# A change to a kernel

A Trainium2 kernel in raw Bass. Each change is traced through the code before it is run; then its result is given, and at the end why.

## The inputs

From the reference program:

~~~python
kernel_name = 'mk_recurrent_d2_jaxref_r8_2af2d1'
~~~

The reference program's inputs, by name, type and shape:

~~~text
L0_attn_x: float32 [8, 512, 128]
L0_attn_Wq: float32 [128, 128]
L0_attn_bq: float32 [128]
L0_attn_Wk: float32 [128, 128]
L0_attn_bk: float32 [128]
L0_attn_Wv: float32 [128, 128]
L0_attn_bv: float32 [128]
L0_attn_Wp: float32 [128, 128]
L0_attn_bp: float32 [128]
L0_ffn_gate_w: float32 [128, 8]
L0_ffn_w_gate: float32 [8, 128, 256]
L0_ffn_w_up: float32 [8, 128, 256]
L0_ffn_w_down: float32 [8, 256, 128]
L0_ffn_ws_gate: float32 [128, 256]
L0_ffn_ws_up: float32 [128, 256]
L0_ffn_ws_down: float32 [256, 128]
L1_attn_Wq: float32 [256, 128]
L1_attn_Wk: float32 [256, 128]
L1_attn_Wv: float32 [128, 128]
L1_attn_Wo: float32 [128, 128]
L1_ffn_cn_w1: float32 [128, 128]
L1_ffn_cn_b1: float32 [128]
L1_ffn_cn_w2: float32 [128, 64]
L1_ffn_cn_b2: float32 [64]
L1_ffn_cn_w3: float32 [64, 32]
L1_ffn_cn_b3: float32 [32]
L1_ffn_cn_w4: float32 [32, 1]
L1_ffn_cn_b4: float32 [1]
L1_ffn_gc_w1: float32 [128, 64]
L1_ffn_gc_b1: float32 [64]
L1_ffn_gc_w2: float32 [64, 32]
L1_ffn_gc_b2: float32 [32]
L1_ffn_gc_w3: float32 [32, 1]
L1_ffn_gc_b3: float32 [1]
L1_ffn_adaptive_range: float32 [1]
~~~

## The kernel

This version passes the check below. Parts that the changes do not touch are left out, as marked.

~~~python
from contextlib import ExitStack
import numpy as np
import concourse.bass as bass
from concourse import mybir
F32 = mybir.dt.float32
BF16 = mybir.dt.bfloat16
F32R = mybir.dt.float32r
U32 = mybir.dt.uint32
I32 = mybir.dt.int32
ALU = mybir.AluOpType
ACT = mybir.ActivationFunctionType
AX_X = mybir.AxisListType.X
P = 128
C = 128
B, T = 8, 512
TT = T // P
NT = B * TT
H, DH = 16, 8
DQ1 = 16
GH = 4
NG = H // GH
STRIP = P // GH
NCOMP = C + H
STEPS = NG * TT
PAIRS = ((0, 0), (0, 1), (1, 0), (1, 1), (0, 2), (2, 0))
KROWS = 96
HALVES = ((0, 0), (0, 1), (1, 0))
HROWS = DH * len(HALVES)
# ... lines 29 to 44 left out
def wait(engine, semaphore, count):
    if isinstance(count, int) and count <= 0:
        return
    engine.wait_ge(semaphore, count)
def shape_constants():
# ... lines 50 to 53 left out
    for g in range(NG):
        for j in range(GH):
            h, at = GH * g + j, STRIP * j + (DH + 1) * (g % 2)
# ... lines 57 to 60 left out
    for j in range(GH):
        for c in range(NG):
            h, at = GH * j + c, STRIP * j + (DH + 1) * (c % 2)
# ... lines 64 to 66 left out
    sign = np.ones((P, 1), np.float32)
# ... lines 68 to 77 left out
def build_program(nc, io):
    with ExitStack() as whole:
        def keep(name, shape, dt=F32):
            return whole.enter_context(nc.sbuf_tensor(name, shape, dt))
        S = {}
        S["bank"] = [whole.enter_context(nc.psum_tensor(f"bank{i}", [P, T], F32)) for i in range(2)]
        S["quad"] = whole.enter_context(nc.psum_tensor("quad", [P, 4, T], F32))
# ... lines 85 to 115 left out
        S["spread"] = [nc.dram_tensor(f"spread{i}", (2, GH, NG, STRIP, T), F32).ap() for i in range(2)]
# ... lines 117 to 121 left out
def attention0(nc, io, S):
    scale = DH ** -0.5
    with ExitStack() as ctx:
        def sb(name, shape, dt=F32):
            return ctx.enter_context(nc.sbuf_tensor("a0_" + name, shape, dt))
        def sem(name):
            return ctx.enter_context(nc.semaphore("a0_" + name))
        full = [sb(f"full{i}", [P, T]) for i in range(2)]
        parts = [sb(f"parts{i}", [P, 2, T], F32R) for i in range(2)]
        qs, ks = ([S[name][i // 2][:, 8 * (i % 2):8 * (i % 2) + 8, :].rearrange("p h t -> p (h t)").bitcast(F32)
# ... lines 132 to 137 left out
        nparts = sb("nparts", [DQ1, 2, P], F32R)
# ... lines 139 to 144 left out
        top, total, inv, lead, top0, top1, norm = (sb(n, [P, NT]) for n in ("top", "total", "inv", "lead", "top0", "top1", "norm"))
        second_w, place = sb("second_w", [P, NT]), sb("place", [P, NT])
        HALF = NT // 2
        before = [sb(f"before{i}", [P, HALF + NT, E]) for i in range(2)]
        used, full_units, first_unit, last_unit = sb("used", [P, E, MOST]), *(sb(n, [P, E]) for n in ("full_units", "first_unit", "last_unit"))
        earlier, passed, expert = sb("earlier", [P, E, E]), sb("passed", [P, ROOM, E - 1]), sb("expert", [P, ROOM])
        slot = [sb(f"slot{k}", [P, NT], I32) for k in range(TOPK)]
        padded, packed = sem("padded"), sem("packed")
        placed, first_in, second_set, second_in = sem("placed"), sem("first_in"), sem("second_set"), sem("second_in")
        w, sign, diff, binary, weights = (probs[:, n, :].rearrange("p (n c) -> p n c", n=4) for n in range(5))
        w1 = probs[:, 5:7, :].rearrange("p n t -> p (n t)").rearrange("p (n c) -> p n c", c=C)
        alpha = sb("alpha", [P, 8])
        biases, laid = sb("biases", [1, 2, C]), sb("laid", [1, 2, C])
        laid_out = sem("laid_out")
        loaded, loaded_vp, loaded1 = sem("wqk_loaded"), sem("wvp_loaded"), sem("w1_loaded")
        ident_in, small = sem("ident_in"), sem("small_loaded")
        signed, summed, meaned, differed = sem("signed"), sem("summed"), sem("meaned"), sem("differed")
        rebuilt, multiplied = sem("rebuilt"), sem("multiplied")
        qk_bias_mm, qk_bias = sem("qk_bias_mm"), sem("qk_bias")
# ... lines 164 to 175 stand in the diff
        n_high = sem("n_high")
        av_mm, o_read = sem("av_mm"), sem("o_read")
        bias_mm, bias_done = sem("bias_mm"), sem("bias_done")
        zeroed, filled = sem("zeroed"), sem("filled")
        rec = sem("rec")
# ... lines 181 to 186 left out
        QUADS = B * NG
        LAST = QUADS * TT
        AHEAD = 8
        STACK = 16 * 2
        WRITES = 16 * 2 * len(HALVES)
        ROWS = 16 * 2 * GH
# ... lines 193 to 195 left out
            return (3, 7) if b == 0 else (9, 11)
        def values_at(b):
            return 11 if b == 0 else 13
        units = []
# ... lines 200 to 205 stand in the diff
                units.append(("gather", s // 16 - 1, GATHER_AT.index(s % 16)))
            if s >= 16 and s % 16 == PROJECT_AT:
                units.append(("proj", s // 16 - 1, 0))
            if s == COUNT_AT:
# ... lines 210 to 221 stand in the diff
            cols += [("s", s, j) for j in range(GH)]
            if t == TURN_AT and b >= 1:
                cols.append(("y", b - 1, 0))
            if t in qk_at(b) and b + LEAD < B:
                cols.append(("qk", b + LEAD, qk_at(b).index(t)))
            if t == values_at(b) and b + 1 < B:
                cols.append(("v", b + 1, 0))
        cols.append(("y", B - 1, 0))
        col_no = {u: n for n, u in enumerate(cols)}
# ... lines 231 to 234 left out
        def tiles(c):
            return slice(TT * c, TT * (c + 1))
        @block.sync
        def _(sp):
            def spread(b, op):
# ... lines 240 to 245 stand in the diff
                wait(sp, written, WRITES * (b + 1))
                if b == 0:
# ... lines 248 to 260 stand in the diff
                          .then_inc(rows_in[quad % 2], 16)
            def load_net(name, source, times):
                dst, a = S["net"][name], io["L1_ffn_" + source]
                for n in range(times):
                    rows = a.shape[0]
                    sp.dma_start(dst[rows * n:rows * (n + 1), :], a).then_inc(S["net_in"], 16)
            def load_bias(k, source, times):
                a = io["L1_ffn_" + source].rearrange("(c o) -> c o", o=1)
                for n in range(times):
                    rows = a.shape[0]
                    sp.dma_start(S["net"]["bias"][rows * n:rows * (n + 1), k:k + 1], a).then_inc(S["net_in"], 16)
# ... lines 272 to 284 left out
            sp.dma_start(S["bp"][:, :], io["L0_attn_bp"].rearrange("(o c) -> o c", o=1).broadcast_to([P, C])).then_inc(small, 16)
            wait(sp, ones_set, 2)
            for spread_ in S["spread"]:
                for op in range(2):
                    sp.dma_start(spread_[op, :, NG - 1].rearrange("r m t -> m r t"), yn[:, :, :].rearrange("p t c -> p (t c)"))\
                      .then_inc(ones_in, 16)
            for c in range(3, B):
                load_x(c)
# ... lines 293 to 301 stand in the diff
                    sp.dma_start(w1[:, 2 * n + k, :], src).then_inc(loaded1, 16)
# ... lines 303 to 308 stand in the diff
                        max_rows(NG * b + 2 + c)
                    if c == 2 and b + LEAD < B:
                        spread(b + LEAD, 0)
                        spread(b + LEAD, 1)
                    if c == 3 and b + LEAD < B:
                        stack(b + LEAD)
# ... lines 315 to 317 left out
            for k, (source, times) in enumerate((("cn_b1", 1), ("cn_b2", 2), ("cn_b3", 4))):
# ... lines 319 to 321 left out
            for k, source in ((3, "cn_b4"), (6, "gc_b3"), (7, "adaptive_range")):
                sp.dma_start(S["net"]["bias"][:, k:k + 1], io["L1_ffn_" + source].rearrange("(o c) -> o c", o=1).broadcast_to([P, 1]))\
                  .then_inc(S["net_in"], 16)
        @block.gpsimd
        def _(pool):
            def split_one(b, op, done):
                f, pt = full[op], parts[op]
                wait(pool, col_free, col_no["qk", b, op] + 1)
                if b >= 1:
                    wait(pool, written, WRITES * b)
# ... lines 332 to 342 stand in the diff
                pool.memset(va[i][:, :, :, :].bitcast(U32), 0).then_inc(zeroed, 1)
                pool.memset(nmax[i][:, :], 0.0)
                pool.memset(before[i][:, 0:HALF, :], 0.0)
                pool.wait_ge(zeroed, i + 1)
                pool.memset(va[i][:, :, 0::2, DH:DH + 1], 1.0)
                pool.memset(va[i][:, :, 1::2, 2 * DH + 1:2 * DH + 2], 1.0).then_inc(filled, 1)
            pool.wait_ge(ident_in, 48)
# ... lines 350 to 361 stand in the diff
                pads = io["shape_constants"][:, CONST_COLS + PAIR_COLS:]
                pool.dma_start(S["sorted"][P * PADS * m:P * PADS * (m + 1), :].rearrange("(p n) c -> p (n c)", p=P), pads).then_inc(padded, 16)
            def pack_weights(n):
                if n < 2:
# ... lines 366 to 372 left out
            def sort_rows(k, t, done):
                pool.indirect_dma_start(S["sorted"], bass.IndirectOffsetOnAxis(ap=slot[k][:, t:t + 1], axis=0),
                                        S["rows"][:, t, :], None).then_inc(done, 16)
# ... lines 376 to 378 left out
            for s in range(LAST):
# ... lines 380 to 389 left out
                if s >= SORT_STEP and k < TOPK:
                    if k == 0 and n == 0:
                        pool.wait_ge(scaled, B)
# ... lines 393 to 395 left out
                    if k == 1 and n == 0:
                        pool.wait_ge(first_in, 16 * NT)
# ... lines 398 to 404 left out
            pool.wait_ge(second_in, 16 * NT)
        @block.tensor
        def _(pe):
            def q_k(b, op):
                n = col_no["qk", b, op]
                wait(pe, col_free, max(n - 2, col_no["x", b, 0] + 1))
                pe.matmul(col_bank(n)[:, :], wT[:, op * C:(op + 1) * C], S["xnT"][:, T * b:T * (b + 1)], start=True, stop=True)\
                  .then_inc(col_mm, 1)
# ... lines 413 to 419 left out
            def gates(h):
                n = col_no["gates", h, 0]
                wait(pe, small, 48)
                wait(pe, col_free, max(n - 2, col_no["x", GH * h + GH - 1, 0] + 1))
                for j in range(GH):
                    c = GH * h + j
                    last = pe.matmul(col_bank(n)[STRIP * j:STRIP * (j + 1), :], S["gate"][:, :], S["xnT"][:, T * c:T * (c + 1)],
                                     start=True, stop=True, skip_group_check=True)
                last.then_inc(col_mm, 1)
            def logits():
                n = row_no["logits", 0, 0]
                wait(pe, row_free, n - 1)
                wait(pe, col_free, col_no["gates", 1, 0] + 1)
# ... lines 433 to 436 left out
            def output_bias():
                wait(pe, small, 48)
                wait(pe, col_free, col_no["w", 1, 0] + 1)
                pe.matmul(S["quad"][:, 2, 0:C], S["bv"][:, 0:1].broadcast_to([C, P]), wT[:, 3 * C:4 * C],
                          start=True, stop=True).then_inc(bias_mm, 1)
            def maxima(m, i):
# ... lines 443 to 449 stand in the diff
                    r = 2 * (1 - i) + k
                    at = slice(STRIP * r, STRIP * r + HROWS)
                    last = pe.matmul(row_slot(n)[:, k, :], qs[b % 4][at, c, qt * P:(qt + 1) * P].bitcast(F32R),
                                     ks[b % 4][at, c, :].bitcast(F32R), start=True, stop=True)
                last.then_inc(row_mm, 1)
            def turn(quad):
                n = row_no["turn", quad, 0]
                wait(pe, row_free, max(n - 1, row_no["max", TT * quad + TT - 1, 1] + 1))
                pe.transpose(row_slot(n)[:, 0, 0:P], nmax[quad % 2][:, :], S["ident"]).then_inc(row_mm, 1)
            def score(s, j):
                n = col_no["s", s, j]
                quad, kt = s // TT, s % TT
                b, c = quad // NG, quad % NG
                if kt == 0 and j == 0:
                    wait(pe, rows_in[quad % 2], ROWS * (quad // 2 + 1))
                wait(pe, col_free, n - 2)
                at = slice(STRIP * j, STRIP * j + HROWS + 2)
                pe.matmul(col_bank(n)[:, :], ks[b % 4][at, c, kt * P:(kt + 1) * P].bitcast(F32R),
                          qs[b % 4][at, c, :].bitcast(F32R), start=True, stop=True).then_inc(col_mm, 1)
            def weigh(s, part):
                b, c, kt = s // 16, s % 16 // TT, s % TT
                if part == 0:
                    wait(pe, col_free, col_no["s", s, GH - 1] + 1)
                    if kt == 0 and c % 2 == 0:
                        wait(pe, o_read, 2 * b + c // 2)
                at = slice(T // 2 * part, T // 2 * (part + 1))
# ... lines 476 to 481 left out
            def gather(b, u):
                n = row_no["gather", b, u]
                wait(pe, row_free, n - 1)
# ... lines 485 to 493 left out
            def turn_y(b):
                n = col_no["y", b, 0]
                wait(pe, col_free, n - 2)
                wait(pe, row_free, row_no["gather", b, 1] + 1)
# ... lines 498 to 500 left out
            def project(b):
                n = row_no["proj", b, 0]
                wait(pe, row_free, n - 1)
# ... lines 504 to 508 left out
            def count():
                n = row_no["count", 0, 0]
                pe.wait_ge(route_step, 18)
                wait(pe, row_free, n - 1)
                chosen = both[:, :, :].rearrange("p t e -> p (t e)")
                pe.matmul(row_slot(n)[:, 0, 0:NT * E], S["tri"], chosen, start=True, stop=True)
                pe.matmul(row_slot(n)[:, 1, 0:NT * E], S["ones"], chosen, start=True, stop=True).then_inc(row_mm, 1)
            def turn_w(k):
                n = col_no["w", k, 0]
                pe.wait_ge(multiplied, k + 1)
# ... lines 519 to 522 left out
            def turn_x(c):
                n = col_no["x", c, 0]
                pe.wait_ge(scaled, c + 1)
                wait(pe, col_free, n - 2)
                for t in range(TT):
                    last = pe.transpose(col_bank(n)[:, t * P:(t + 1) * P], x[:, TT * c + t, :], S["ident"])
                last.then_inc(col_mm, 1)
            def turn_w1(k):
                n = col_no["w1", k, 0]
                pe.wait_ge(loaded1, 16 * 6)
                wait(pe, col_free, n - 2)
                for i in range(4 - 2 * k):
                    last = pe.transpose(col_bank(n)[:, i * P:(i + 1) * P], w1[:, 4 * k + i, :], S["ident"])
                last.then_inc(col_mm, 1)
            pe.wait_ge(ident_in, 48)
            turn_w(0)
            pe.wait_ge(laid_out, 2)
# ... lines 540 to 543 left out
            turn_x(0)
            q_k(0, 0)
            q_k(0, 1)
            turn_x(1)
            turn_w(1)
            q_k(1, 0)
            q_k(1, 1)
# ... lines 551 to 587 stand in the diff
                score(s, 1)
                if s + AHEAD < LAST:
                    maxima(s + AHEAD, 0)
                if s >= 1:
                    weigh(s - 1, 0)
                score(s, 2)
                score(s, 3)
                if s + AHEAD < LAST:
                    maxima(s + AHEAD, 1)
# ... lines 597 to 600 left out
                if t in qk_at(b) and b + LEAD < B:
                    q_k(b + LEAD, qk_at(b).index(t))
# ... lines 603 to 619 left out
        def _(act):
            def read_qk(b, op):
# ... lines 622 to 627 left out
                act.activation(full[op][:, :], col_bank(n)[:, :], ACT.Identity, bias=S["bqk"][:, op:op + 1]).then_inc(col_free, 1)
            def read_v(b):
# ... lines 630 to 635 left out
                act.activation(va[b % 2][:, :, 1::2, DH + 1:2 * DH + 1], got[:, :, 1::2, :], ACT.Copy).then_inc(col_free, 1)
            def exps(s):
                for j in range(GH):
# ... lines 639 to 642 left out
                    act.activation(probs[:, (GH * s + j) % 8, :], col_bank(n)[:, :], ACT.Exp, scale=scale).then_inc(col_free, 1)
            def read_o(b, half):
                wait(act, av_mm, 16 * b + 8 * half + 8)
                if b >= 2 and half == 0:
                    wait(act, row_mm, row_no["gather", b - 2, 1] + 1)
                act.activation(osb[b % 2][:, half, :], av[:, :], ACT.Copy).then_inc(o_read, 1)
            def read_y(b):
                n = col_no["y", b, 0]
                wait(act, col_mm, n + 1)
                if b >= 1:
                    wait(act, row_mm, row_no["proj", b - 1, 0] + 1)
                act.activation(yT[:, :], col_bank(n)[:, :], ACT.Copy).then_inc(col_free, 1)
            def root(c):
                act.wait_ge(varied, c + 1)
                act.activation(std[:, tiles(c)], vare[:, tiles(c)], ACT.Sqrt).then_inc(rooted, 1)
            def store(c):
# ... lines 659 to 664 stand in the diff
                act.activation(by_expert[:, h, :], col_bank(n)[:, :], ACT.Copy).then_inc(col_free, 1)
            act.dma_start(S["x"][:, 0:TT, :], io["L0_attn_x"].rearrange("b (t p) c -> b p t c", p=P)[0]).then_inc(S["x_loaded"][0], 16)
            act.dma_start(w[:, 2, :], io["L0_attn_Wv"]).then_inc(loaded_vp, 16)
            act.dma_start(w[:, 3, :], io["L0_attn_Wp"]).then_inc(loaded_vp, 16)
            act.wait_ge(loaded, 32)
            act.activation(sign[:, 0:2, :], w[:, 0:2, :], ACT.Sign).then_inc(signed, 1)
            act.wait_ge(loaded_vp, 32)
            act.activation(sign[:, 2:4, :], w[:, 2:4, :], ACT.Sign).then_inc(signed, 1)
            root(0)
            n = col_no["w", 0, 0]
            act.wait_ge(col_mm, n + 1)
            for op in range(2):
                last = act.activation(wT[:, op * C:(op + 1) * C].rearrange("p (d c r) -> p r c d", d=DH, c=NG),
                                      col_bank(n)[:, op * C:(op + 1) * C].rearrange("p (r c d) -> p r c d", r=GH, c=NG), ACT.Copy)
            last.then_inc(col_free, 1)
# ... lines 680 to 702 stand in the diff
            read_qk(2, 1)
            for k in range(2):
                n = col_no["w1", k, 0]
                act.wait_ge(col_mm, n + 1)
                act.activation(S["w1T"][:, T * k:T + 2 * P * k], col_bank(n)[:, 0:T - 2 * P * k], ACT.Copy).then_inc(col_free, 1)
            for s in range(LAST):
# ... lines 709 to 726 left out
        def _(dve):
            def measure(c):
                dve.wait_ge(S["x_loaded"][c], 16)
                for t in range(TT * c, TT * (c + 1)):
                    last = dve.bn_stats(out=stats[:, t, :], in_=x[:, t, :])
                last.then_inc(measured, 1)
                dve.wait_ge(measured, c + 1)
                for t in range(TT * c, TT * (c + 1)):
                    last = dve.bn_aggr(out=mean_var[:, t, :], in_=stats[:, t, :])
                last.then_inc(joined, 1)
                dve.wait_ge(joined, c + 1)
                dve.tensor_scalar(vare[:, tiles(c)], mean_var[:, tiles(c), 1], EPS_LN, None, ALU.add).then_inc(varied, 1)
            def invert(c):
                dve.wait_ge(rooted, c + 1)
                dve.reciprocal(rstd[:, tiles(c)], std[:, tiles(c)]).then_inc(inverted, 1)
            def scale(c):
                dve.wait_ge(inverted, c + 1)
                for t in range(TT * c, TT * (c + 1)):
# ... lines 745 to 796 stand in the diff
                quad, qt = m // TT, m % TT
                at = 2 * TT * (1 - i) + qt
                wait(dve, row_mm, n + 1)
                dve.tensor_reduce(nmax[quad % 2][:, at:at + 2 * TT:TT], row_slot(n)[:, :, :], AX_X, ALU.max, negate=True)\
                   .then_inc(row_free, 1)
            def split_max(quad):
                n = row_no["turn", quad, 0]
                wait(dve, row_mm, n + 1)
                if quad >= 1:
                    wait(dve, rows_in[(quad - 1) % 2], ROWS * ((quad - 1) // 2 + 1))
                m = row_slot(n)[0:DQ1, 0, 0:P]
                dve.tensor_copy(nparts[:, 0, :], m).then_inc(n_high, 1)
                wait(dve, n_high, quad + 1)
                dve.tensor_tensor(nparts[:, 1, :], m, nparts[:, 0, :], ALU.subtract).then_inc(row_free, 1)
            def divide(b, u):
                n = row_no["gather", b, u]
# ... lines 813 to 818 left out
                dve.tensor_tensor(yn[:, 2 * u:2 * u + 2, :].rearrange("p k (h d) -> p k h d", d=DH),
                                  m[:, :, 0:C].rearrange("p k (h d) -> p k h d", d=DH),
                                  rden[:, u, :, :, None].broadcast_to([P, 2, H, DH]), ALU.mult).then_inc(row_free, 1)
            def read_s(b):
                n = row_no["proj", b, 0]
                wait(dve, row_mm, n + 1)
                dve.tensor_tensor(S["s"][:, TT * b:TT * (b + 1), :], row_slot(n)[:, 0, :].rearrange("p (t c) -> p t c", t=TT),
                                  S["bp"][:, None, :].broadcast_to([P, TT, C]), ALU.add).then_inc(row_free, 1)
            def over(a):
                return a[:, :, None].broadcast_to([P, NT, E])
            def read_logits():
                n = row_no["logits", 0, 0]
                wait(dve, row_mm, n + 1)
                for h, (done, by) in enumerate(((route_step, 1), (row_free, 1))):
                    dve.tensor_copy(prob[:, HALF * h:HALF * (h + 1), :].rearrange("p (j m) e -> p j m e", j=GH),
                                    row_slot(n)[:, h, :].rearrange("p (m j q) -> p j m q", m=TT, j=GH)[:, :, :, 0:E]).then_inc(done, by)
            rev = S["rev"].rearrange("p (o e) -> p o e", o=1).broadcast_to([P, NT, E])
            def choose(n):
                if n == 2:
                    dve.wait_ge(route_step, 1)
                    wait(dve, row_free, row_no["logits", 0, 0] + 1)
                    dve.tensor_reduce(top[:, :], prob[:, :, :], AX_X, ALU.max).then_inc(route_step, 1)
                elif n == 3:
                    dve.wait_ge(route_step, 2)
                    dve.tensor_tensor(shifted[:, :, :], prob[:, :, :], over(top), ALU.subtract).then_inc(route_step, 1)
                elif n == 4:
                    dve.wait_ge(r_exponents, 1)
                    dve.tensor_reduce(total[:, :], expo[:, :, :], AX_X, ALU.add).then_inc(route_step, 1)
# ... lines 847 to 849 left out
                elif n == 6:
                    dve.wait_ge(route_step, 5)
                    dve.tensor_tensor(prob[:, :, :], expo[:, :, :], over(inv), ALU.mult).then_inc(route_step, 1)
# ... lines 853 to 858 left out
                elif n == 9:
                    dve.wait_ge(route_step, 8)
                    dve.tensor_tensor(expo[:, :, :], mark[:, :, :], rev, ALU.mult).then_inc(route_step, 1)
# ... lines 862 to 867 left out
                elif n == 12:
                    dve.wait_ge(route_step, 11)
                    dve.scalar_tensor_tensor(out=shifted[:, :, :], in0=first_of[:, :, :], scalar=-2.0, in1=prob[:, :, :],
                                             op0=ALU.mult, op1=ALU.add).then_inc(route_step, 1)
# ... lines 872 to 877 left out
                elif n == 15:
                    dve.wait_ge(route_step, 14)
                    dve.tensor_tensor(expo[:, :, :], mark[:, :, :], rev, ALU.mult).then_inc(route_step, 1)
# ... lines 881 to 886 left out
                elif n == 18:
                    dve.wait_ge(route_step, 17)
                    dve.tensor_tensor(both[:, :, :], first_of[:, :, :], second_of[:, :, :], ALU.add).then_inc(route_step, 1)
            def counted():
                n = row_no["count", 0, 0]
                wait(dve, row_mm, n + 1)
                dve.tensor_copy(mark[:, :, :], row_slot(n)[:, 0, 0:NT * E].rearrange("p (t e) -> p t e", e=E)).then_inc(route_step, 1)
                dve.tensor_copy(before[0][:, HALF:, :], row_slot(n)[:, 1, 0:NT * E].rearrange("p (t e) -> p t e", e=E)).then_inc(row_free, 1)
            def add_tiles(n):
                reach, a, z = 1 << n, before[n % 2], before[(n + 1) % 2]
                if n == 0:
                    wait(dve, row_free, row_no["count", 0, 0] + 1)
                    dve.wait_ge(filled, 2)
                dve.wait_ge(route_step, 19 + n)
                dve.tensor_tensor(z[:, HALF:, :], a[:, HALF:, :], a[:, HALF - reach:HALF + NT - reach, :], ALU.add).then_inc(route_step, 1)
            def allot(n):
# ... lines 903 to 908 left out
                elif n == 25:
                    dve.wait_ge(route_step, 25)
                    dve.tensor_reduce(full_units[:, :], used[:, :, :], AX_X, ALU.add).then_inc(route_step, 1)
                elif n == 26:
                    dve.wait_ge(route_step, 26)
                    dve.tensor_tensor(earlier[:, :, :], S["lower"].rearrange("p (e j) -> p e j", e=E),
                                      full_units[:, None, :].broadcast_to([P, E, E]), ALU.mult).then_inc(route_step, 1)
                elif n == 27:
                    dve.wait_ge(route_step, 27)
                    dve.tensor_reduce(first_unit[:, :], earlier[:, :, :], AX_X, ALU.add).then_inc(route_step, 1)
                elif n == 28:
                    dve.wait_ge(route_step, 28)
                    dve.tensor_tensor(last_unit[:, :], first_unit[:, :], full_units[:, :], ALU.add).then_inc(route_step, 1)
                elif n == 29:
                    dve.wait_ge(route_step, 29)
                    dve.tensor_tensor(passed[:, :, :], S["unit_no"].rearrange("p (u o) -> p u o", o=1).broadcast_to([P, ROOM, E - 1]),
                                      last_unit[:, None, 0:E - 1].broadcast_to([P, ROOM, E - 1]), ALU.is_ge).then_inc(route_step, 1)
                elif n == 30:
                    dve.wait_ge(route_step, 30)
                    dve.tensor_reduce(expert[:, :], passed[:, :, :], AX_X, ALU.add).then_inc(route_step, 1)
# ... lines 929 to 931 left out
                elif n == 32:
                    dve.wait_ge(route_step, 32)
                    dve.tensor_tensor(expo[:, :, :], mark[:, :, :], sums[:, HALF - 1:HALF + NT - 1, :], ALU.add).then_inc(route_step, 1)
                elif n == 33:
                    dve.wait_ge(route_step, 33)
                    dve.scalar_tensor_tensor(out=shifted[:, :, :], in0=first_unit[:, None, :].broadcast_to([P, NT, E]), scalar=float(UNIT),
                                             in1=expo[:, :, :], op0=ALU.mult, op1=ALU.add).then_inc(route_step, 1)
            def send(n):
                if n == 34:
                    dve.wait_ge(route_step, 34)
                    dve.tensor_tensor(expo[:, :, :], shifted[:, :, :], first_of[:, :, :], ALU.mult).then_inc(route_step, 1)
                elif n == 35:
                    dve.wait_ge(route_step, 35)
                    dve.tensor_reduce(place[:, :], expo[:, :, :], AX_X, ALU.add).then_inc(route_step, 1)
                elif n == 36:
                    dve.wait_ge(route_step, 36)
                    dve.tensor_scalar(slot[0][:, :], place[:, :], -1.0, None, ALU.add).then_inc(placed, 1)
                    dve.tensor_tensor(norm[:, :], top0[:, :], top1[:, :], ALU.add).then_inc(route_step, 1)
                elif n == 37:
                    dve.wait_ge(route_step, 37)
                    dve.tensor_scalar(total[:, :], norm[:, :], 1e-20, None, ALU.add).then_inc(route_step, 1)
# ... lines 953 to 955 left out
                elif n == 39:
                    dve.wait_ge(route_step, 39)
                    dve.tensor_tensor(S["rows"][:, :, WCOL], top0[:, :], inv[:, :], ALU.mult).then_inc(placed, 1)
                    dve.tensor_tensor(second_w[:, :], top1[:, :], inv[:, :], ALU.mult).then_inc(route_step, 1)
                elif n == 40:
                    dve.wait_ge(route_step, 40)
                    dve.tensor_tensor(expo[:, :, :], shifted[:, :, :], second_of[:, :, :], ALU.mult).then_inc(route_step, 1)
                elif n == 41:
                    dve.wait_ge(route_step, 41)
                    dve.tensor_reduce(place[:, :], expo[:, :, :], AX_X, ALU.add).then_inc(route_step, 1)
                elif n == 42:
                    dve.wait_ge(route_step, 42)
                    dve.wait_ge(placed, 2)
# ... lines 969 to 979 stand in the diff
                    maxima(s + AHEAD, 0)
                if s + AHEAD < LAST:
                    maxima(s + AHEAD, 1)
                if t in GATHER_AT and b >= 1:
# ... lines 984 to 988 left out
                if (s + AHEAD) % TT == 0 and s + AHEAD <= LAST:
                    split_max((s + AHEAD) // TT - 1)
# ... lines 991 to 1003 left out
def moe(nc, io, S):
    SHARED = 2 * B
    ALL = UNITS + SHARED
    NX, NW, NY = 6, 4, 4
    with ExitStack() as ctx:
        def sb(name, shape, dt=F32):
            return ctx.enter_context(nc.sbuf_tensor("m_" + name, shape, dt))
        def sem(name):
            return ctx.enter_context(nc.semaphore("m_" + name))
# ... lines 1013 to 1022 left out
        root = sb("root", [P, 1])
# ... lines 1024 to 1027 left out
        rows_in = [sem(f"rows_in{i}") for i in range(NY)]
# ... lines 1029 to 1042 left out
        def _(sp):
# ... lines 1044 to 1051 left out
            def load_y(c):
                wait(sp, x_done, c - NY + 1)
                for k in range(TOPK):
                    rows = S["outcome"][TOKENS * k + T * c:TOKENS * k + T * (c + 1), :]
                    sp.dma_start(yl[c % NY][:, k, :, :], rows.rearrange("(p t) c -> p t c", t=TT)).then_inc(rows_in[c % NY], 16)
            def load_xl(c):
                sp.dma_start(xl[c % NY][:, :, :], io["L0_attn_x"][c].rearrange("(t p) c -> p t c", p=P)).then_inc(rows_in[c % NY], 16)
# ... lines 1059 to 1081 left out
        def _(pool):
# ... lines 1083 to 1089 left out
            for c in range(B):
                pool.wait_ge(rows_in[c % NY], 48 * (c // NY + 1))
                pool.tensor_tensor(yl[c % NY][:, 0, :, :], yl[c % NY][:, 0, :, :], yl[c % NY][:, 1, :, :], ALU.add).then_inc(paired, 1)
        @block.tensor
        def _(pe):
            def turn(u):
                pe.wait_ge(x_in[u % NX], 16 * (u // NX + 1))
                wait(pe, xt_done, u - 1)
                for k in range(SPAN):
                    last = pe.transpose(S["quad"][:, 2 + u % 2, k * P:(k + 1) * P], xr[u % NX][:, k, 0:C], S["ident"])
                last.then_inc(xt_mm, 1)
# ... lines 1101 to 1169 left out
        def _(dve):
            def multiply(n):
# ... lines 1172 to 1174 left out
                dve.tensor_tensor(hid[n % 2][:, :, :], act_g[n % 2][:, :, :],
                                  S["quad"][:, n % 2, :].rearrange("p (k n) -> p k n", k=CHUNKS), ALU.mult).then_inc(h_done, 1)
# ... lines 1177 to 1193 left out
            def measure(c):
                dve.wait_ge(x_done, c + 1)
                for t in range(TT * c, TT * (c + 1)):
                    last = dve.bn_stats(out=S["stats"][:, t, :], in_=S["x"][:, t, :])
                last.then_inc(measured, 1)
                dve.wait_ge(measured, c + 1)
                for t in range(TT * c, TT * (c + 1)):
                    dve.bn_aggr(out=S["mean_var"][:, t, :], in_=S["stats"][:, t, :])
# ... lines 1202 to 1217 left out
def second_layer(nc, io, S):
    CYCLES = 3
    D2, D3 = C // 2, C // 4
    GROUP = 4
    SLOTS = CYCLES * B // GROUP
    ALL = SLOTS * GROUP
    with ExitStack() as ctx:
        def sb(name, shape, dt=F32):
            return ctx.enter_context(nc.sbuf_tensor("a1_" + name, shape, dt))
        def sem(name):
            return ctx.enter_context(nc.semaphore("a1_" + name))
# ... lines 1229 to 1231 left out
        qs, ks = [q[0:KROWS] for q in S["qs"]], [k[0:KROWS] for k in S["ks"]]
# ... lines 1233 to 1243 left out
        vare, std, rstd = (of_late(NT) for n in range(3))
# ... lines 1245 to 1255 left out
        xnT, mean_var, out, W = S["xnT"], S["mean_var"], S["out"], S["net"]
        bias = W["bias"]
# ... lines 1258 to 1266 left out
        v_mm, v_read, summed = sem("v_mm"), sem("v_read"), sem("summed")
# ... lines 1268 to 1272 left out
        quad, av, misc = S["quad"], S["av"], S["bank"][0]
# ... lines 1274 to 1276 left out
        scaled, turned, stored, averaged = sem("scaled"), sem("turned"), sem("stored"), sem("averaged")
# ... lines 1278 to 1288 left out
        STACK = 16 * 2 * len(PAIRS)
# ... lines 1290 to 1303 left out
        def _(sp):
            def stack(b, par, half, rows=range(len(PAIRS))):
                done = stack_b if half else stack_a
                wait(sp, done, STACK * b)
                wait(sp, split, 4 * b + 2 + 2 * half)
                wait(sp, s_mm, 64 * (b - 2) + 32 * (half + 1))
                heads = slice(8 * half, 8 * half + 8)
                for n in rows:
                    for op, (dst, part) in enumerate(((qs, PAIRS[n][0]), (ks, PAIRS[n][1]))):
                        sp.dma_start(dst[par][DQ1 * n:DQ1 * (n + 1), heads, :], parts[2 * half + op][:, part, :]).then_inc(done, 16)
            def store(b):
                wait(sp, so_out, 16 * b)
                wait(sp, so_done, b + 1)
                sp.dma_start(io["out"][b].rearrange("(t p) c -> p t c", p=P), so[:, :, :]).then_inc(so_out, 16)
# ... lines 1318 to 1325 left out
            for n in range(ALL):
                swap(n)
                if B <= n < B + 2 * len(PAIRS):
                    half, row = divmod(n - B, len(PAIRS))
# ... lines 1330 to 1384 left out
        def _(pe):
            def q_k(b, par, k):
                half, op = k // 2, k % 2
                w = S["wk1T"] if op else S["wq1T"]
                wait(pe, qk_read, 4 * b + k)
                to = S["misc"] if b < 2 else misc2
                pe.matmul(to[:, :], w[:, half * P:(half + 1) * P], S["xnT"][:, T * b:T * (b + 1)], start=True, stop=True).then_inc(qk_mm, 1)
# ... lines 1392 to 1477 left out
            def turn_x(c):
                pe.wait_ge(scaled, c + 1)
                wait(pe, stored, c - 1)
                for t in range(TT):
                    last = pe.transpose(quad[:, 2 + c % 2, t * P:(t + 1) * P], xc[:, TT * c + t, :], S["ident"])
                last.then_inc(turned, 1)
# ... lines 1484 to 1493 left out
            def layer3(k):
                wait(pe, lay[1], 2 * k + 2)
                wait(pe, lay[2], k)
                for i in range(GROUP):
                    at = slice(D2 * (i % 2), D2 * (i % 2 + 1))
# ... lines 1499 to 1501 left out
            def layer4(n):
# ... lines 1503 to 1505 left out
                at = slice(D3 * (n % GROUP), D3 * (n % GROUP + 1))
# ... lines 1507 to 1581 left out
        def _(act):
# ... lines 1583 to 1624 left out
            def store(c):
                act.wait_ge(turned, c + 1)
                act.activation(xnT[:, T * c:T * (c + 1)], quad[:, 2 + c % 2, :], ACT.Copy).then_inc(stored, 1)
# ... lines 1628 to 1709 left out
        def _(dve):
# ... lines 1711 to 1715 left out
            def mask(b, t):
                kt = t % TT
                at = 4 * ((16 * b + t) % 3)
# ... lines 1719 to 1789 left out
            dve.tensor_scalar(half[:, 2:3], bias[:, AR:AR + 1], 0.3, S["sign"], ALU.mult, ALU.mult)
            dve.tensor_scalar(half[:, 3:4], bias[:, AR:AR + 1], 0.7, S["sign"], ALU.mult, ALU.mult)
            dve.tensor_scalar(half[:, 4:5], S["sign"], 0.1, None, ALU.mult).then_inc(g_vec, 1)
# ... lines 1793 to 1830 left out
def kernel(**inputs):
# ... lines 1832 to 1837 left out
    for name, a in arrays.items():
        io[name[3:]] = nc.dram_tensor(name, a.shape, mybir.dt.from_np(a.dtype), kind="ExternalInput").ap()
    io["out"] = nc.dram_tensor("out_0", (B, T, C), F32, kind="ExternalOutput").ap()
# ... lines 1841 to 1843 left out
~~~

## The check

Each version is built for the chip and then run in the instruction-level simulator with its race detector on. The run must end, and the outputs must be finite and agree with the reference within bounds. A version can fail by a data race, a semaphore race, a deadlock, NaN or inf, wrong values, a read of memory that it has not written, or a refusal by the build. The simulator fills memory that was never written with NaN and refuses most reads of bytes that still belong to an earlier tile. The race detector takes semaphore waits and drains, with what follows from them, as order. Queue order serves between TensorE's matmuls and transposes, except in the row-tile case below; on another engine it does not order a compute instruction's write after an earlier compute instruction's read, whatever the distance. It also counts as data races, when nothing orders them, two engines on one PSUM bank and 32-partition quadrant, reads included; two matmuls from different row tiles of one tiling mode into one bank and quadrant; and two Pool instructions in which different Q7 cores both read or both write the same 16 partitions, the cores being counted from each operand's start partition. A wait on an engine's compute instruction covers its earlier compute instructions. Most reads of SBUF or PSUM bytes last written under another tensor's name are refused, padding included.

## Change 1, to the kernel above

~~~diff
--- before.py
+++ after.py
@@ -164,12 +164,12 @@
         ones_set, ones_in = sem("ones_set"), sem("ones_in")
         x, xnT = S["x"], S["xnT"]
         stats, mean_var = S["stats"], S["mean_var"]
-        vare, std, rstd = sb("vare", [P, NT]), sb("std", [P, NT]), sb("rstd", [P, NT])
+        vare, std, rstd, minus = sb("vare", [P, NT]), sb("std", [P, NT]), sb("rstd", [P, NT]), sb("minus", [P, NT])
         measured, joined, varied, rooted = sem("measured"), sem("joined"), sem("varied"), sem("rooted")
-        inverted, scaled = sem("inverted"), sem("scaled")
+        inverted, scaled, offset = sem("inverted"), sem("scaled"), sem("offset")
         written = sem("written")
         high, first_high, split_q, split_k = sem("high"), sem("first_high"), sem("split_q"), sem("split_k")
-        stacked = [sem("stacked0"), sem("stacked1")]
+        stacked, first_quad = [sem("stacked0"), sem("stacked1")], sem("first_quad")
         rows_in = [sem("rows_in0"), sem("rows_in1")]
         row_mm, row_free = sem("row_mm"), sem("row_free")
         col_mm, col_free = sem("col_mm"), sem("col_free")
@@ -200,6 +200,8 @@
         for s in range(-AHEAD, LAST):
             if s + AHEAD < LAST:
                 units.append(("max", s + AHEAD, 0))
+            if s + AHEAD == TT:
+                units.append(("turn", 0, 0))
             if s + AHEAD < LAST:
                 units.append(("max", s + AHEAD, 1))
             if s >= 16 and s % 16 in GATHER_AT:
@@ -210,12 +212,12 @@
                 units.append(("count", 0, 0))
             if s == LOGITS_AT:
                 units.append(("logits", 0, 0))
-            if (s + AHEAD) % TT == 0 and TT <= s + AHEAD <= LAST:
+            if (s + AHEAD) % TT == 0 and TT < s + AHEAD <= LAST:
                 units.append(("turn", (s + AHEAD) // TT - 1, 0))
         units += [("gather", B - 1, 0), ("gather", B - 1, 1), ("proj", B - 1, 0)]
         row_no = {u: n for n, u in enumerate(units)}
         cols = [("w", 0, 0), ("x", 0, 0), ("qk", 0, 0), ("qk", 0, 1), ("x", 1, 0), ("w", 1, 0), ("qk", 1, 0), ("qk", 1, 1), ("v", 0, 0),
-                ("x", 2, 0), ("x", 3, 0), ("x", 4, 0), ("x", 5, 0), ("x", 6, 0), ("x", 7, 0), ("gates", 0, 0), ("gates", 1, 0),
+                *(("x", c, 0) for c in range(2, B)), ("gates", 0, 0), ("gates", 1, 0),
                 ("qk", 2, 0), ("qk", 2, 1), ("w1", 0, 0), ("w1", 1, 0)]
         for s in range(LAST):
             b, t = s // 16, s % 16
@@ -240,6 +242,8 @@
                 wait(sp, (split_q, split_k)[op], b + 1)
                 if op == 0:
                     wait(sp, stacked[b % 2], STACK * (b // 2))
+                    if b == 2:
+                        wait(sp, first_quad, STACK)
                 for n, pair in enumerate(HALVES):
                     sp.dma_start(S["spread"][b % 2][op, :, n].rearrange("r m t -> m r t"), parts[op][:, pair[op], :].bitcast(F32)).then_inc(written, 16)
             def stack(b):
@@ -248,13 +252,15 @@
                     wait(sp, ones_in, 64)
                 if b >= 4:
                     wait(sp, col_mm, col_no["s", 16 * (b - 4) + 15, GH - 1] + 1)
-                for op, dst in enumerate((qs, ks)):
-                    src = S["spread"][b % 2][op].rearrange("r n (d c) t -> (r n d) (c t)", d=DH)
-                    sp.dma_start(dst[b % 4].rearrange("p c t -> p (c t)"), src).then_inc(stacked[b % 2], 16)
+                parts_of = ((slice(0, 1), first_quad), (slice(1, NG), stacked[0])) if b == 0 else ((slice(0, NG), stacked[b % 2]),)
+                for at, done in parts_of:
+                    for op, dst in enumerate((qs, ks)):
+                        src = S["spread"][b % 2][op].rearrange("r n (d c) t -> (r n d) c t", d=DH)
+                        sp.dma_start(dst[b % 4][:, at, :], src[:, at, :]).then_inc(done, 16)
             def max_rows(quad):
                 b, c = quad // NG, quad % NG
                 wait(sp, row_free, row_no["turn", quad, 0] + 1)
-                for i in range(2):
+                for i in range(2 if quad else 1):
                     for j in range(GH):
                         row = STRIP * j + HROWS + i
                         sp.dma_start(qs[b % 4][row:row + 1, c, :], nparts[TT * j:TT * (j + 1), i, :].bitcast(F32))\
@@ -293,9 +299,6 @@
             spread(0, 0)
             spread(0, 1)
             stack(0)
-            spread(1, 0)
-            spread(1, 1)
-            stack(1)
             for n, name in enumerate(("Wq", "Wk")):
                 for k in range(2):
                     src = io["L1_attn_" + name][k * P:(k + 1) * P, :].rearrange("(h d) c -> d h c", d=DQ1)
@@ -303,6 +306,9 @@
             for n, name in enumerate(("Wv", "Wo")):
                 sp.dma_start(w1[:, 4 + n, :], io["L1_attn_" + name]).then_inc(loaded1, 16)
             sp.dma_start(sel[:, :], io["shape_constants"][:, CONST_COLS:CONST_COLS + PAIR_COLS]).then_inc(sel_in, 16)
+            spread(1, 0)
+            spread(1, 1)
+            stack(1)
             for b in range(-1, B):
                 for c in range(NG):
                     if 0 <= NG * b + 2 + c < QUADS:
@@ -332,11 +338,17 @@
                 pool.tensor_copy(pt[:, 0, :], f[:, :]).then_inc(high, 1)
                 wait(pool, high, 2 * b + op if b else 1)
                 pool.tensor_tensor(pt[:, 1, :], f[:, :], pt[:, 0, :], ALU.subtract).then_inc(done, 1)
-            def scale(c):
-                wait(pool, inverted, c + 1)
-                for t in range(TT * c, TT * (c + 1)):
-                    last = pool.tensor_scalar(x[:, t, :], x[:, t, :], mean_var[:, t, 0:1], rstd[:, t:t + 1], ALU.subtract, ALU.mult)
-                last.then_inc(scaled, 1)
+            def binarise_rest():
+                two = slice(2, 4)
+                pool.wait_ge(signed, 2)
+                pool.wait_ge(loaded_vp, 32)
+                pool.tensor_tensor(diff[:, two, :], sign[:, two, :], w[:, two, :], ALU.subtract).then_inc(differed, 1)
+                pool.wait_ge(differed, 2)
+                pool.tensor_tensor(binary[:, two, :], w[:, two, :], diff[:, two, :], ALU.add).then_inc(rebuilt, 1)
+                pool.wait_ge(rebuilt, 2)
+                pool.wait_ge(meaned, 2)
+                pool.tensor_tensor(weights[:, two, :], binary[:, two, :], alpha[:, 6:8, None].broadcast_to([P, 2, C]), ALU.mult)\
+                    .then_inc(multiplied, 1)
             pool.memset(S["gate"][:, :], 0.0).then_inc(ones_set, 1)
             pool.memset(yn[:, :, :], 1.0).then_inc(ones_set, 1)
             for i in range(2):
@@ -350,12 +362,10 @@
             for op in range(2):
                 pool.tensor_copy(laid[:, op, :].rearrange("o (d c r) -> o r c d", d=DH, c=NG),
                                  biases[:, op, :].rearrange("o (r c d) -> o r c d", r=GH, c=NG)).then_inc(laid_out, 1)
+            binarise_rest()
             split_one(0, 0, split_q)
-            scale(3)
             split_one(1, 0, split_q)
             split_one(1, 1, split_k)
-            for c in range(4, B):
-                scale(c)
             split_one(2, 0, split_q)
             split_one(2, 1, split_k)
             def lay_pads(m):
@@ -443,7 +453,9 @@
                 n = row_no["max", m, i]
                 quad, qt = m // TT, m % TT
                 b, c = quad // NG, quad % NG
-                if m % 16 == 0 and i == 0:
+                if m == 0 and i == 0:
+                    wait(pe, first_quad, STACK)
+                if (m == TT or (m % 16 == 0 and m > 0)) and i == 0:
                     wait(pe, stacked[b % 2], STACK * (b // 2 + 1))
                 wait(pe, row_free, n - 1)
                 for k in range(2):
@@ -551,37 +563,29 @@
             values(0)
             output_bias()
             turn_x(2)
+            turn_x(3)
+            turn_x(4)
             pe.wait_ge(qk_bias, 1)
             pe.wait_ge(bias_done, 1)
             for s in range(-AHEAD, 0):
                 maxima(s + AHEAD, 0)
-                if s == -8:
-                    turn_x(3)
-                if s == -7:
-                    turn_x(5)
-                if s == -6:
-                    turn_x(7)
-                if s == -5:
+                if s + AHEAD == TT:
+                    turn(0)
+                if s == -3:
                     gates(1)
+                if s == -1:
+                    q_k(2, 1)
+                maxima(s + AHEAD, 1)
+                if s in (-8, -7, -6):
+                    turn_x(s + 13)
                 if s == -4:
-                    q_k(2, 1)
-                if s == -3:
-                    turn_w1(1)
-                maxima(s + AHEAD, 1)
+                    gates(0)
+                if s == -2:
+                    q_k(2, 0)
                 if s == LOGITS_AT:
                     logits()
-                if s + AHEAD == TT:
-                    turn(0)
-                if s == -8:
-                    turn_x(4)
-                if s == -7:
-                    turn_x(6)
-                if s == -6:
-                    gates(0)
-                if s == -5:
-                    q_k(2, 0)
-                if s == -4:
-                    turn_w1(0)
+            turn_w1(0)
+            turn_w1(1)
             for s in range(LAST):
                 b, t = s // 16, s % 16
                 score(s, 0)
@@ -659,6 +663,11 @@
                 n = col_no["x", c, 0]
                 wait(act, col_mm, n + 1)
                 act.activation(xnT[:, T * c:T * (c + 1)], col_bank(n)[:, :], ACT.Copy).then_inc(col_free, 1)
+            def normalise(c):
+                wait(act, offset, c - 2)
+                for t in range(TT * c, TT * (c + 1)):
+                    last = act.activation(x[:, t, :], x[:, t, :], ACT.Identity, bias=minus[:, t:t + 1], scale=rstd[:, t:t + 1])
+                last.then_inc(scaled, 1)
             def store_gates(h):
                 n = col_no["gates", h, 0]
                 wait(act, col_mm, n + 1)
@@ -680,23 +689,31 @@
             store(0)
             root(1)
             read_qk(0, 0)
+            root(2)
             read_qk(0, 1)
             store(1)
             n = col_no["w", 1, 0]
             act.wait_ge(col_mm, n + 1)
             act.activation(wT[:, 2 * C:4 * C], col_bank(n)[:, 0:2 * C], ACT.Copy).then_inc(col_free, 1)
-            root(2)
             root(3)
             read_qk(1, 0)
+            normalise(3)
             read_qk(1, 1)
             act.wait_ge(filled, 1)
             read_v(0)
             root(4)
             store(2)
+            normalise(4)
             for c in range(5, B):
                 root(c)
-            for c in range(3, B):
-                store(c)
+                store(c - 2)
+                normalise(c)
+            store(B - 2)
+            store(B - 1)
+            wait(act, row_free, row_no["turn", 0, 0] + 1)
+            for j in range(GH):
+                row = STRIP * j + HROWS + 1
+                act.dma_start(qs[0][row:row + 1, 0, :], nparts[TT * j:TT * (j + 1), 1, :].bitcast(F32)).then_inc(rows_in[0], 16)
             store_gates(0)
             store_gates(1)
             read_qk(2, 0)
@@ -745,52 +762,57 @@
                     last = dve.tensor_scalar(x[:, t, :], x[:, t, :], mean_var[:, t, 0:1], rstd[:, t:t + 1],
                                              ALU.subtract, ALU.mult)
                 last.then_inc(scaled, 1)
-            def binarise(k):
-                two = slice(2 * k, 2 * k + 2)
-                dve.wait_ge(signed, k + 1)
+            def lay_offset(c):
+                dve.wait_ge(inverted, c + 1)
+                dve.scalar_tensor_tensor(out=minus[:, tiles(c)], in0=mean_var[:, tiles(c), 0], scalar=-1.0, in1=rstd[:, tiles(c)],
+                                         op0=ALU.mult, op1=ALU.mult).then_inc(offset, 1)
+            def binarise():
+                two = slice(0, 2)
+                dve.wait_ge(signed, 1)
                 dve.tensor_tensor(diff[:, two, :], sign[:, two, :], w[:, two, :], ALU.subtract).then_inc(differed, 1)
-                dve.wait_ge(summed, k + 1)
-                dve.tensor_scalar(alpha[:, 4 + 2 * k:6 + 2 * k], alpha[:, two], 1.0 / C, None, ALU.mult).then_inc(meaned, 1)
-                dve.wait_ge(differed, k + 1)
+                dve.wait_ge(summed, 1)
+                dve.tensor_scalar(alpha[:, 4:6], alpha[:, two], 1.0 / C, None, ALU.mult).then_inc(meaned, 1)
+                dve.wait_ge(differed, 1)
                 dve.tensor_tensor(binary[:, two, :], w[:, two, :], diff[:, two, :], ALU.add).then_inc(rebuilt, 1)
-                dve.wait_ge(rebuilt, k + 1)
-                dve.wait_ge(meaned, k + 1)
-                dve.tensor_tensor(weights[:, two, :], binary[:, two, :], alpha[:, 4 + 2 * k:6 + 2 * k, None].broadcast_to([P, 2, C]), ALU.mult)\
+                dve.wait_ge(rebuilt, 1)
+                dve.wait_ge(meaned, 1)
+                dve.tensor_tensor(weights[:, two, :], binary[:, two, :], alpha[:, 4:6, None].broadcast_to([P, 2, C]), ALU.mult)\
                    .then_inc(multiplied, 1)
             dve.wait_ge(loaded, 32)
             dve.tensor_reduce(alpha[:, 0:2], w[:, 0:2, :], AX_X, ALU.add, apply_absolute_value=True).then_inc(summed, 1)
-            binarise(0)
+            binarise()
             measure(0)
             dve.wait_ge(loaded_vp, 32)
             dve.tensor_reduce(alpha[:, 2:4], w[:, 2:4, :], AX_X, ALU.add, apply_absolute_value=True).then_inc(summed, 1)
+            dve.wait_ge(summed, 2)
+            dve.tensor_scalar(alpha[:, 6:8], alpha[:, 2:4], 1.0 / C, None, ALU.mult).then_inc(meaned, 1)
             invert(0)
             scale(0)
             dve.wait_ge(qk_bias_mm, 1)
             dve.tensor_copy(S["bqk"][:, :], S["quad"][:, 3, 0:2]).then_inc(qk_bias, 1)
             measure(1)
-            binarise(1)
             invert(1)
             scale(1)
             measure(2)
+            invert(2)
+            scale(2)
             n = col_no["qk", 0, 1]
             wait(dve, col_free, n + 1)
             dve.tensor_copy(parts[1][:, 0, :], full[1][:, :]).then_inc(first_high, 1)
             dve.wait_ge(first_high, 1)
             dve.tensor_tensor(parts[1][:, 1, :], full[1][:, :], parts[1][:, 0, :], ALU.subtract).then_inc(split_k, 1)
-            invert(2)
-            scale(2)
             measure(3)
             measure(4)
             invert(3)
-            measure(5)
-            invert(4)
-            measure(6)
-            invert(5)
-            measure(7)
-            invert(6)
+            lay_offset(3)
+            for c in range(5, B):
+                measure(c)
+                invert(c - 1)
+                lay_offset(c - 1)
             dve.wait_ge(bias_mm, 1)
             dve.tensor_tensor(S["bp"][:, :], S["quad"][:, 2, 0:C], S["bp"][:, :], ALU.add).then_inc(bias_done, 1)
-            invert(7)
+            invert(B - 1)
+            lay_offset(B - 1)
             dve.wait_ge(filled, 2)
             def maxima(m, i):
                 n = row_no["max", m, i]
@@ -969,11 +991,11 @@
                     dve.tensor_scalar(slot[1][:, :], place[:, :], -1.0, None, ALU.add).then_inc(placed, 1)
             for s in range(-AHEAD, 0):
                 maxima(s + AHEAD, 0)
+                if s + AHEAD == TT:
+                    split_max(0)
                 maxima(s + AHEAD, 1)
                 if s == LOGITS_AT:
                     read_logits()
-                if s + AHEAD == TT:
-                    split_max(0)
             for s in range(LAST):
                 b, t = s // 16, s % 16
                 if s + AHEAD < LAST:
~~~

### Trace

1. The hunks in order.
 - New SBUF `minus` [P, NT]; new semaphores `offset`, `first_quad`.
 - `units`: ("turn",0,0) moves between ("max",4,0) and ("max",4,1). `cols` is respelled with the same order of x.
 - `spread` waits `first_quad` at b == 2. `stack(0)` splits into c = 0 on `first_quad` and c = 1..3 on `stacked[0]`. `max_rows(0)` sends only i = 0 rows.
 - SP queue: `spread(1,*)`, `stack(1)` come after the w1 loads.
 - Pool: `scale(c)` removed, `binarise_rest` added.
 - PE: `maxima` waits; the prologue order of turn_x, gates, q_k, turn_w1.
 - ACT: `normalise`, i = 1 row DMAs, reordered root and store.
 - DVE: `lay_offset`, binarise split, reordering, `split_max(0)` earlier.

2. Row order. AHEAD = 8, so s = -4 gives s+AHEAD = 4 = TT. Units: max(0..3, both), max(4,0), turn 0, max(4,1), so turn 0 has n = 9. PE emits maxima(4,0), turn(0), maxima(4,1); DVE emits maxima(4,0), split_max(0), maxima(4,1). `turn` waits row_free for max(n-1, row_no["max",3,1]+1) = max(8,8) = 8. The main loop at s = -4 is excluded by TT < s+AHEAD. LOGITS_AT is after max(s,1) in both the units and the PE code. If LOGITS_AT were -4, the units still place logits after max(4,1). Consistent.
 nmax: maxima(4) writes nmax[1], the turn reads nmax[0]. max(8,0) rewrites nmax[0] at s = 0; its DVE wait on row_mm is above turn's. Closed.

3. Column order on PE. cols: w0, x0, qk00, qk01, x1, w1, qk10, qk11, v0 (n=8), x2 (9), x3 (10), x4 (11), x5 (12), x6 (13), x7 (14), gates0 (15), gates1 (16), qk20 (17), qk21 (18), w1_0 (19), w1_1 (20).
 PE: turn_x 2, 3, 4; s=-8: turn_x(5), -7: 6, -6: 7; -4: gates(0); s=-3: gates(1) before maxima(.,1); -2: q_k(2,0); -1: q_k(2,1) before maxima(.,1); then turn_w1(0), (1). The order matches cols.
 ACT must free in that order: read_v(0), store(2), then loop c=5: root(5), store(3), normalise(5); c=6: store(4), normalise(6); c=7: store(5), normalise(7); store(6), store(7); gates 0, 1; qk 2. The order matches.

4. Does `normalise` order give a deadlock? turn_x(c) waits scaled >= c+1. scaled increments: DVE scale(0), (1), (2); ACT normalise(3..7). Total 8. Can the increments be swapped? scaled 3 is met by DVE scale(2); normalise(3) waits offset >= 1, which follows DVE invert(3), later than scale(2) on DVE. lay_offset waits inverted >= 4, and invert(3) is after scale(2) in queue order; a wait on an engine's instruction covers earlier ones. So scale(2)'s increment precedes normalise(3)'s. The removed Pool chain waited inverted instead. Closed.
 offset: c=3 gives 1, wait c-2 = 1; c=7 waits 5. Five increments. Closed.

5. ACT against DVE progress. ACT: root(3) waits varied 4, from DVE measure(3), which follows split_k work that waits col_free for qk01 (n+1 = 4). ACT frees w0, x0, qk00, qk01 through read_qk(0,1), preceded by root(2), waiting varied 3 from measure(2). DVE measure(2) is before the col_free wait. invert(2) waits rooted 3 = root(2), sitting before read_qk(0,1). DVE scale(2) then split. Before it DVE waits qk_bias_mm 1, PE-produced after w0; unchanged in position relative to the DVE. root(1) precedes read_qk(0,0), and DVE's measure(1) is after the qk_bias_mm wait; unchanged from before. The PE lines 540 to 543 are not printed; they waited on laid_out from Pool, before binarise_rest. No cycle.
 DVE invert(1) waits rooted 2, root(1): fine.
 turn_w(1) on PE waits multiplied 2, from Pool binarise_rest, which needs signed 2, loaded_vp, differed 2, rebuilt 2, meaned 2. The meaned increments come from DVE after summed 2. Pool reaches this after ident_in and the laid copies. ACT signed comes early. Closed.

6. Are differed, rebuilt and multiplied now incremented by two engines unordered? DVE binarise waits differed >= 1, rebuilt >= 1, and turn_w(0) waits multiplied >= 1. Pool's `differed` increment follows only signed >= 2 and loaded_vp >= 32, plus filled memsets, ident_in, small or laid_out matters. ACT signed 2 comes after loaded, loaded_vp. Nothing there needs the DVE diff. So Pool's differed increment could reach 1 first, and DVE's `differed >= 1` could be met by Pool rather than by DVE's own tensor_tensor. Is Pool behind any DVE signal earlier? Printed Pool waits before binarise_rest: `zeroed`, `ident_in` 48, and perhaps a biases load wait in lines 350-361. The first of those lines up to the copies is left out; the copies read `biases`, loaded by DMA, so a natural wait is a DMA semaphore. No printed line makes Pool wait on DVE.
 DVE's own binarise: waits signed 1, diff [0:2] increments differed; waits differed 1. If Pool's increment fires while DVE's diff is pending, the wait may be met by either. The reverse also holds: Pool's `differed >= 2` needs both total increments, so that one is sound. `rebuilt`: Pool's increment follows differed >= 2, i.e. after DVE's diff, but DVE's rebuild waits nothing of Pool, so Pool's rebuilt can come before DVE's, and DVE's `rebuilt >= 1` can be met by it. Then DVE's multiply would read binary[0:2] unwaited. multiplied: Pool needs rebuilt 2 and meaned 2, and meaned 2 is incremented by DVE's second mean, after its multiply 0 in queue. So Pool's multiply is ordered after DVE's. Only differed and rebuilt are exposed.

7. Which class reports first? The exposed wait `dve.wait_ge(differed, 1)` can be met by an increment from a different engine: Pool's `.then_inc(differed, 1)` is unordered with the DVE wait. Since DVE's own increment can meet that wait too, this is a semaphore race. Could the DVE wait order before it via signed? Pool waits signed 2, ACT's increments are by ACT only; no DVE dependence on either side. A data race on diff[0:2] would be the consequence: once the wait does not prove DVE's write, the read of diff is unordered. The semaphore race is the more direct report.

8. Remaining places. ACT's row DMAs write qs[0] rows HROWS+1, c = 0, after row_free >= turn0+1 = 10, covering nparts; stack(0)'s c = 0 write of those rows is covered transitively, since maxima waited first_quad STACK. rows_in[0] then totals 16*8 = ROWS from two queues, and score waits the full count. The next rows_in[0] user is quad 2, whose max_rows(2) waits on a later turn, which does not itself wait for rows_in[0] of quad 0. However split_max(1) waits rows_in[0] >= ROWS before turn 1 is freed, so quad 2's rows follow. Closed.
 first_quad STACK = 32: two DMAs, satisfied. stacked[0]: the two remaining give 32. At m == TT, PE waits stacked[0] 32. Closed.
 binarise_rest operands: SBUF FP32 with legal broadcast, on Pool and not PSUM. sign[2:4] and w[2:4] are covered by signed 2 and loaded_vp.
 normalise overwrites x in place on ACT: bn_stats of x(c) on DVE precedes lay_offset. Closed.

9. Forecast: the semaphores `differed` and `rebuilt`, now incremented by DVE and Pool without mutual order, let DVE's `>= 1` waits be met by Pool's increments. Only an unseen Pool wait on DVE before line 361 could close this, and nothing printed implies one. The schedule makes Pool late in time, but the detector judges order, not timing. A semaphore race is expected, ahead of the data race it implies.

Verdict before the run: it fails with a semaphore race (chance of passing: 14 in 100).

### Result

The version failed with a semaphore race.

~~~text
SemaphoreRace: Pool (I-510) increments semaphore 124:a0_differed from 1 to 2 and is not ordered after DVE (I-5688)'s wait for it >= 1, which can be met by DVE (I-5684) (incremented it to 1) and also by this update: on hardware the wait may pass after either.
~~~

## Trying a fix

Step 6 found it: Pool's I-510 is the `differed` increment in `binarise_rest`, and DVE's I-5688 waits `differed` >= 1, counting I-5684. `rebuilt` is exposed likewise. Waiting for DVE's `rebuilt` increment before either Pool increment orders both, since DVE's `differed` wait precedes it.

~~~diff
--- before.py
+++ after.py
@@ -341,4 +341,5 @@
             def binarise_rest():
                 two = slice(2, 4)
+                pool.wait_ge(rebuilt, 1)
                 pool.wait_ge(signed, 2)
                 pool.wait_ge(loaded_vp, 32)
~~~

Only DVE can meet Pool's new `rebuilt` >= 1, because Pool's own increment follows it. Pool's `differed` increment then follows DVE's wait, and its `rebuilt` increment follows the increment that DVE's wait counts. `multiplied` is ordered by `meaned` >= 2, and no count changes. DVE's `binarise` needs nothing printed from Pool, so no cycle appears. The remaining risk is a second fault hidden by this early one, in the reordered prologue or the split row DMAs. Chance of passing: 82 in 100.

The patched version passed the check.

The run confirms that Pool's wait for `rebuilt` >= 1 orders both shared increments; the patched version was not run on a chip. It cures the fault with more order than needed: Pool's subtract can no longer overlap DVE's subtract and add in `binarise`. Separate semaphores for Pool's two steps would keep that overlap. No second fault showed in the reordered prologue or the split row DMAs.

## Why change 1 failed

The rule is that an increment which a wait for at least a count did not count, and which could also meet it, must be ordered after that wait, or after the increments it counted. The message names an update that is not so ordered and could also meet the wait.

Before the change DVE did both halves, so the second half's increments followed the first half's waits in one queue.

On a chip an early Pool increment would release DVE's read of `diff` or `binary`; the Trainium skill says the DRAIN does not make a same-engine read-after-write safe. Harm is possible, though timing may hide it; not run.

The trace in hindsight. The forecast was right. Step 6 decided it: it named the two exposed semaphores, and cleared `multiplied` because Pool needs `meaned` 2, which DVE increments after its first multiply in queue.

Step 8's count holds: `ROWS = 16 * 2 * GH` is 128, and the four i = 0 DMAs plus ACT's four give 8 × 16 = 128. Its "rows HROWS+1" is shorthand for `STRIP * j + HROWS + 1`, that is 25, 57, 89 and 121. Step 5 is inexact in "The meaned increments come from DVE after summed 2": the first follows `summed` 1, and only the second, which Pool's wait needs, follows `summed` 2.

Step 6 is wrong that lines before the copies are left out, and so is step 9 in allowing for an unseen Pool wait before line 361: lines 350 to 361 stand in the diff. Pool's only waits before `binarise_rest` are `zeroed`, which Pool increments itself, and `ident_in`. What the DMAs behind `ident_in`, and ACT's `signed`, wait for rests in part on left-out lines; the message settles that nothing there orders Pool's `differed` increment after DVE's wait. Step 5 is also wrong that the wait for `laid_out` is in the unprinted lines 540 to 543: `pe.wait_ge(laid_out, 2)` is printed just above them. The patched version's pass bears out steps 4 and 8 on `scaled`, `offset` and `rows_in`, whose lines the patch leaves alone.

To carry over. When half of a chain moves from one engine to another and both halves keep the same counting semaphore, check every wait for a lower count, on whichever engine it stands: each increment that it does not count and that could also meet it must be ordered after it, or after the increments that it counts.
